# A change to a kernel

A Trainium2 kernel in raw Bass. Each change is traced through the code before it is run; then its result is given, and at the end why.

## The inputs

The reference program's inputs, by name, type and shape:

~~~text
L0_attn_x: float32 [8, 1024, 256]
L0_attn_W_in: float32 [768, 256]
L0_attn_W_out: float32 [256, 256]
L0_ffn_routing_W: float32 [8, 256]
L0_ffn_expert_bias: float32 [8]
L0_ffn_sW1: float32 [256, 128]
L0_ffn_sb1: float32 [128]
L0_ffn_sW2: float32 [128, 256]
L0_ffn_sb2: float32 [256]
L0_ffn_rW1: float32 [8, 256, 128]
L0_ffn_rb1: float32 [8, 128]
L0_ffn_rW2: float32 [8, 128, 256]
L0_ffn_rb2: float32 [8, 256]
L0_c: float32 [8, 256]
L0_wmod: float32 [256, 1536]
~~~

## The kernel

This version passes the check below. Parts that the changes do not touch are left out, as marked.

~~~python
import concourse.bass as bass
from concourse import mybir
from contextlib import ExitStack
import math
import numpy as np
B, S, D = 8, 1024, 256
P = 128
KD = D // P
H, DH = 16, 16
E = 8
NE = E + 1
K = 2
LOG1P = (2.0000000076817583, 0.666663216413768, 0.40024595230747134, 0.2796515774481493, 0.2815777836368378)
HID = 4 * D // E
CT = 512
NT = CT // P
CB = S // CT
NC = B * CB
ORDER = 6
ND = ORDER - 1
CLIP = 1.0 - 1e-6
HPH = H // KD
QS = 32
# ... lines 24 to 52 left out
    for (n, half), (g, r) in ROWS.items():
# ... lines 54 to 65 left out
def build(nc, x_d, w_in_d, w_out_d, rout_d, ebias_d, sw1_d, sb1_d, sw2_d, sb2_d,
# ... lines 67 to 71 left out
    EPS_LN, EPS_DEN = 1e-5, 1e-7
    ctx = ExitStack()
    with ctx:
        def sb(name, shape, dt=f32):
            return ctx.enter_context(nc.sbuf_tensor(name, shape, dt))
        def sem(name):
            return ctx.enter_context(nc.semaphore(name))
# ... lines 79 to 83 left out
        ident = cv["ident"]
# ... lines 85 to 108 left out
        stats = sb("stats", [P, 2, NT, 6])
        mean_var = sb("mean_var", [P, NT, 2])
        ms = sb("ms", [P, 2, 12, NT])
# ... lines 112 to 116 left out
        feat = sb("feat", [P, NF, KD, CT])
        K0, K1, Q0, Q1, V0, KS, KT3, KA, KT5, QSQ, QT3, QA, QT5, W = range(14)
        attn = feat[:, W + 1]
# ... lines 120 to 146 left out
        c_rows, silu_c, rt_rows = (slot(KT5, 3 * D)[:, n * D:(n + 1) * D] for n in range(3))
# ... lines 148 to 156 left out
        graw, gsign, gabs, gfull = tmp(2 * D), tmp(2 * D), tmp(2 * D), tmp(2 * D)
# ... lines 158 to 166 left out
        b1_rows, b1T, eb = tmp_late(HID), tmp_late(NE), tmp_late(1)
        rtF = tmp_late(KD * QS).rearrange("p (k e) -> p k e", k=KD)
        r2f, r2h, r2l = tmp_late(D), tmp_late(D), tmp_late(D)
        assert at_late[0] <= NG * CT and NT * D == KD * HID * (E // 2)
        tr = [ctx.enter_context(nc.psum_tensor(f"tr{k}", [P, CT], f32)) for k in range(2)]
        ring = [ctx.enter_context(nc.psum_tensor(f"ring{k}", [P, CT], f32)) for k in range(2)]
        cfb = ctx.enter_context(nc.psum_tensor("cfb", [P, CT], f32))
        misc = ctx.enter_context(nc.psum_tensor("misc", [P, CT], f32))
        acc = [ctx.enter_context(nc.psum_tensor(f"acc{k}", [P, 2, D], f32)) for k in range(2)]
        x_loaded = [sem(f"x_loaded{p}") for p in range(CB)]
        x1_stored = [sem(f"x1_stored{p}") for p in range(CB)]
# ... lines 178 to 188 stand in the diff
        high_ready = [sem(f"high{n}_ready") for n in range(2)]
        low_ready = [sem(f"low{n}_ready") for n in range(2)]
        ring_filled, ring_copied = sem("ring_filled"), sem("ring_copied")
# ... lines 192 to 194 left out
        odd_ready = sem("odd_ready")
        weighted = sem("values_weighted")
        weighted5 = sem("values_weighted_order_5")
        scanned = sem("prefix_sums")
        carried, kcarried = sem("carried"), sem("head_sums_carried")
# ... lines 200 to 206 stand in the diff
        inv_written, inv_spread = sem("inverse_written"), sem("inverse_spread")
        attn_ready = sem("attention_ready")
        projected = sem("projected")
        wo_ready = sem("w_out_gated")
        x1_ready = sem("x1_ready")
        logits_ready, logT_ready, log_tok = sem("logits"), sem("logits_copied"), sem("logits_by_token")
        log_parts = sem("logit_parts")
# ... lines 214 to 216 left out
        split_T, cf_ready = sem("combine_transposed"), sem("combine_rows")
        cf_written, cf_spread = sem("combine_written"), [sem(f"combine_spread{n}") for n in range(3)]
        hidw_ready = sem("hidden_weighted")
# ... lines 220 to 226 stand in the diff
        x_v = x_d.rearrange("b (c t p) d -> b c p t d", c=CB, p=P)
        o_v = out_d.rearrange("b (c t p) d -> b c p t d", c=CB, p=P)
        ALL = dict(norm=True, qkv=True, attn=True, second=True, ffn=True)
        def some(*names):
            return {k: k in names for k in ALL}
        FIRST = [(0, 0, some("norm", "qkv", "attn")), (0, 1, some("norm", "qkv", "attn", "second"))]
# ... lines 233 to 236 left out
        def number(i, p):
            return CB * i + p
        def is_last(i, p):
            return isinstance(i, int) and number(i, p) == CB * B - 1
        def later(i, p, n):
            return i + (p + n) // CB, (p + n) % CB
# ... lines 243 to 252 left out
        HALVES = ["k0", "k1", "q0", "q1", "v0", "v1"]
        CHUNK0 = {u: (k, k % 2) for k, u in enumerate(HALVES)}
        def ge(eng, s, value):
            if not isinstance(value, int) or value > 0:
                eng.wait_ge(s, value)
# ... lines 258 to 263 left out
        def gate(which):
            return gates[:, which:which + 1].to_broadcast([P, 2, D])
        def f(n):
            return feat[:, n]
        def bias_bank(m):
            return (acc[0][:, 0], cfb, acc[1][:, 0])[m // 2]
# ... lines 270 to 295 stand in the diff
            if n == 0:
                dve.wait_ge(x_loaded[p], 16 * (i + 1))
            src = xin_of(i, p) if n == 0 else x1[:, p]
            for t in range(NT):
                if n == 1:
# ... lines 301 to 306 stand in the diff
            for t in range(NT):
                last = nc.scalar.activation(ntok[:, t], xin_of(i, p)[:, t], ACT.Copy, accum_out=ms[:, 0, 0, t:t + 1])
            last.then_inc(sums_ready, 1)
        def token_means(pool, i, p):
            c = number(i, p) - CB
            pool.wait_ge(sums_ready, c + 1)
            nc.gpsimd.tensor_tensor(ms[:, 0, 1], ms[:, 0, 0], k_("-1/D", NT), ALU.mult).then_inc(means_ready, 1)
        def token_squares(act, i, p):
            act.wait_ge(means_ready, number(i, p) - CB + 1)
            act.sem_inc(squares_begun, 1)
# ... lines 317 to 320 left out
        def inv_std_of_squares(pool, i, p):
            c = number(i, p)
            n = c - CB
            pool.wait_ge(token_squares_ready, n + 1)
            pool.wait_ge(norm_ready[0], c)
            nc.gpsimd.tensor_tensor(ms[:, 0, 4], ms[:, 0, 2], k_("1/D", NT), ALU.mult).then_inc(var_steps, 1)
            pool.wait_ge(var_steps, 3 * n + 1)
            nc.gpsimd.tensor_tensor(ms[:, 0, 3], ms[:, 0, 4], k_("eps", NT), ALU.add).then_inc(var_steps, 1)
            pool.wait_ge(var_steps, 3 * n + 2)
            nc.gpsimd.tensor_tensor(ms[:, 0, 9], ms[:, 0, 3], k_("-half", NT), ALU.pow).then_inc(var_steps, 1)
            pool.wait_ge(var_steps, 3 * n + 3)
            nc.gpsimd.tensor_tensor(ms[:, 0, 11], ms[:, 0, 1], ms[:, 0, 9], ALU.mult).then_inc(rstd_ready[0], 1)
# ... lines 333 to 355 left out
        s_tr = sem("setup_transposed")
        s_silu, s_scT = sem("setup_silu"), sem("setup_scT")
        s_hi, s_mods, s_modps, s_gps, s_g1, s_g2 = (sem(f"setup_{n}") for n in (
            "high_parts", "mods", "mod_products", "gate_products", "gate_sign", "gate_abs"))
        s_late_mods, s_bqkv, s_graw = sem("late_mod_products"), sem("setup_qkv_biases"), sem("gates_copied")
        s_woutT, s_scaled = sem("w_out_transposed"), sem("late_mods")
        s_bias, s_b1T, s_r2 = sem("setup_bias_products"), sem("setup_b1T"), sem("setup_r2")
        s_winT, s_rtT, s_wo, s_pow = sem("setup_winT"), sem("setup_rtT"), sem("setup_wo"), sem("setup_exponents")
        with nc.Block() as block:
            @block.sync
            def _(sp):
# ... lines 367 to 384 left out
            def _(pool):
# ... lines 386 to 396 left out
            def _(act):
                act.dma_start(c_rows[0:B, :], c_d).then_inc(in_c, 16)
                act.dma_start(const[:, :], const_d).then_inc(in_const, 16)
                act.dma_start(wmod_a, wmod_d[:, 0:2 * D].rearrange("(k p) n -> p k n", p=P)).then_inc(in_wmod, 16)
                act.dma_start(rt_rows[0:E, :], rout_d).then_inc(in_small, 16)
                act.dma_start(b1_rows[0:1, :], sb1_d.rearrange("(a h) -> a h", a=1)).then_inc(in_small, 16)
                act.dma_start(b1_rows[1:NE, :], rb1_d).then_inc(in_small, 16)
# ... lines 404 to 406 left out
                for m in range(6):
                    act.wait_ge(s_tr, 2 + m)
# ... lines 409 to 411 left out
                    last.then_inc(s_winT, 1)
                act.wait_ge(s_winT, 6)
                nc.scalar.activation(winH[:, :, :], winT, ACT.Copy).then_inc(s_hi, 1)
                normalise_first(act, 0, 0)
            @block.vector
            def _(dve):
# ... lines 418 to 423 stand in the diff
                mp = misc[:, 0:2 * KD * B].rearrange("p (v k b) -> p v k b", v=2, k=KD)
                for v in range(2):
                    last = nc.vector.tensor_scalar(mods[:, v], mp[:, v], float(v % 2), None, ALU.add)
                last.then_inc(s_mods, 1)
            @block.tensor
            def _(pe):
# ... lines 430 to 433 left out
                last.then_inc(s_tr, 1)
                pe.wait_ge(in_win, 16)
                for m in range(6):
                    if m >= 2:
                        pe.wait_ge(s_winT, m - 1)
# ... lines 439 to 441 left out
                    last.then_inc(s_tr, 1)
                pe.wait_ge(in_wmod, 16)
                pe.wait_ge(s_scT, 1)
                for v in range(2):
                    for ch in range(KD):
                        o = (v * KD + ch) * B
                        for k in range(KD):
                            last = nc.tensor.matmul(misc[:, o:o + B], wmod_a[:, k, v * D + ch * P:v * D + (ch + 1) * P],
# ... lines 450 to 459 stand in the diff
            def store_x1(i, p):
                sp.wait_ge(x1_ready, 2 * number(i, p) + 2)
                sp.dma_start(o_v[i, p], x1[:, p]).then_inc(x1_stored[p], 16)
            def load_gate(i, which):
                sp.dma_start(gates[:, which], gate_rows[i, which * D:(which + 1) * D].partition_broadcast(P)) \
                    .then_inc(gate_loaded[which], 16)
            def spread_inverse(i, p):
# ... lines 467 to 469 left out
                sp.wait_ge(added[0], 16 * (c + 1))
                sp.wait_ge(inv_written, 16 * (c + 1))
                for k in range(KD):
                    rows = inv_rows[k * HPH:(k + 1) * HPH].unsqueeze(1).to_broadcast([HPH, DH, CT])
                    sp.dma_start(attn[:, k], rows).then_inc(inv_spread, 16)
            def spread_weights(i, p):
# ... lines 476 to 481 left out
                for n, (a, b) in enumerate(((0, 1), (1, NW))):
                    sp.dma_start(cfw[:, a:b], cf_rows[a:b].partition_broadcast(P)).then_inc(cf_spread[n], 16)
            def spread_last_weights(i, p):
                c = number(i, p)
                sp.wait_ge(hidw_ready, E * c + E - NW)
# ... lines 487 to 495 stand in the diff
                if loads or i < B:
                    spread_inverse(i, p)
                if number(i, p) and number(i, p) <= CB * B:
                    spread_weights(*later(i, p, -1))
                if i < B and not is_last(i, p):
# ... lines 501 to 506 stand in the diff
                load(sp, 1, p)
            sp.wait_ge(s_g2, 1)
            sp.dma_start(gate_rows, gfull[0:B, :]).then_inc(in_gates, 16)
            sp.wait_ge(in_gates, 16)
            for p in range(CB):
# ... lines 512 to 520 left out
            for h in range(2):
                sp.wait_ge(out_added, h + 1)
                sp.dma_start(o_v[B - 1, CB - 1][:, 2 * h:2 * h + 2], fin[:, 2 * h:2 * h + 2]).then_inc(last_stored, 16)
            sp.wait_ge(x1_stored[0], 16 * B)
            sp.wait_ge(stored[0], 16 * B)
            sp.wait_ge(x1_stored[CB - 1], 16 * (B - 1))
            sp.wait_ge(stored[CB - 1], 16 * (B - 1))
            sp.wait_ge(last_stored, 2 * 16)
        @block.gpsimd
        def _(pool):
            g = nc.gpsimd
            def weigh_order_5(i, p):
# ... lines 533 to 538 stand in the diff
                if n < 2:
                    pool.wait_ge(products, ND * c + 2 * n + 2)
                else:
                    pool.wait_ge(added[0], 16 * c + 16)
                    pool.wait_ge(added[1], 16 * c + 16)
                into, of = ((W, W + 1), (W + 4, W + 3), (W, W + 4))[n]
                pool.sem_inc(sum_begun, 1)
                g.dma_start(f(into), f(of), accum_op=ALU.add).then_inc(added[n], 16)
            def exps(i, p):
                c = number(i, p)
                pool.wait_ge(log_parts, NLOG * c + 4)
                ge(pool, soft_steps, NSOFT * c)
                g.tensor_tensor(best[:, U].rearrange("p t k -> p (t k)"), k_("e", NT * K),
                                best[:, NEG].rearrange("p t k -> p (t k)"), ALU.pow).then_inc(exp_ready, 1)
            def scores(i, p):
                c = number(i, p)
                pool.wait_ge(soft_steps, NSOFT * c + NSOFT)
                ge(pool, cf_steps, NCF * c)
                b = best[:, AC].rearrange("p t k -> p (t k)")
                g.tensor_tensor(b, best[:, PL].rearrange("p t k -> p (t k)"), k_("half", NT * K),
                                ALU.pow).then_inc(score_ready, 1)
# ... lines 560 to 580 left out
            def add_to_output(i, p):
                pool.wait_ge(x1_stored[p], 16 * (i + 1))
                pool.wait_ge(ffn_gated, 2 * number(i, p) + 2)
                g.dma_start(o_v[i, p], fin[:, :, :], accum_op=ALU.add).then_inc(stored[p], 16)
            def scale_wo(i):
                pool.wait_ge(gate_loaded[0], 16 * (i + 1))
                if isinstance(i, int) and i == 0:
                    pool.wait_ge(s_wo, 2)
# ... lines 589 to 631 stand in the diff
            for i, p, st in FIRST:
                step(i, p, st)
            with pool.Fori(1, B - 1) as i:
                for p in range(CB):
                    step(i, p, ALL)
            for i, p, st in LAST:
                step(i, p, st)
        @block.scalar
        def _(act):
            a = nc.scalar
            def highs(n, i, p):
                c = number(i, p)
                for k in range(KD):
                    act.wait_ge(transposed[n], 2 * c + k + 1)
                    out = n1H[:, k] if n == 0 else n2H[:, p, k]
                    a.activation(out, tr[k][:, :], ACT.Copy,
                                 scale=col(mods[:, 2 * n + 1, k], i)).then_inc(high_ready[n], 1)
            def copy_qkv(i, p, use, half):
                at, bank = use[half]
                m = HALVES.index(half)
                act.wait_ge(ring_filled, at + 1)
                if m >= 4:
                    ge(act, weighted, (ND - 1) * number(i, p))
                    ge(act, weighted5, number(i, p))
                a.activation(feat[:, (K0 + p, Q0 + p, V0)[m // 2], m % 2], ring[bank][:, :], ACT.Identity,
                             bias=col(bqkv[:, (2, 3, 0, 1, 4, 5)[m]], i)).then_inc(ring_copied, 1)
            def square(i, p, q, which):
                c = number(i, p)
                x, s, qa, qb = ((K0 + p, KS, KA, KT5), (Q0 + p, QSQ, QA, QT5))[q]
                if which == 0:
                    act.wait_ge(clipped, 2 * c + q + 1)
                    ge(act, summed, 2 * c - 1 + q)
                    if q == 0:
                        ge(act, weighted, (ND - 1) * c)
                        ge(act, weighted5, c)
                    else:
                        ge(act, products, ND * c)
                    a.activation(f(s), f(x), ACT.Square).then_inc(squares, 1)
                else:
                    act.wait_ge(squares, 6 * c + 3 * q + 1)
                    a.activation(f((qa, qb)[which - 1]), f(s), ACT.Square,
                                 bias=cv["biases"][:, which - 1:which]).then_inc(squares, 1)
# ... lines 674 to 684 left out
            def hidden(i, p, use, e):
# ... lines 686 to 689 left out
                a.activation(hid[:, e % NG], ring[bank][:, :], ACT.Silu,
                             bias=b1row[:, e:e + 1]).then_inc(ring_copied, 1)
# ... lines 692 to 696 left out
            def combine_rows(i, p):
                c = number(i, p)
                act.wait_ge(split_T, c + 1)
                ge(act, cf_written, 16 * c)
                a.activation(cfT[QS:SPL + E, :], misc[QS:SPL + E, :], ACT.Copy).then_inc(cf_ready, 1)
                a.activation(cfR[:, :], misc[0:SPL, :], ACT.Copy).then_inc(cf_ready, 1)
            def step(i, p, st):
                use = ring_of(i, p, st)
                nxt, prev, exp = later(i, p, 1), later(i, p, -1), later(i, p, -2)
                qkv, attn_, second, ffn = st["qkv"], st["attn"], st["second"], st["ffn"]
                def silu(e):
                    if ffn:
                        hidden(*exp, use, e)
# ... lines 710 to 727 stand in the diff
                    copy_logits(*prev)
                copy("q1")
                silu(3)
                silu(4)
                if st["norm"]:
                    token_sums(act, *later(i, p, 2))
                    token_squares(act, *later(i, p, 2))
                silu(5)
                copy("v0")
                copy("v1")
                silu(6)
                if qkv:
                    for which in range(3):
# ... lines 741 to 748 stand in the diff
                    for which in range(3):
# ... lines 750 to 755 stand in the diff
                a.activation(w1H[:, 1:NE], w1f_routed, ACT.Copy).then_inc(s_hi, 1)
            def late_copies():
                act.wait_ge(s_gps, 1)
                a.activation(graw[0:B], acc[0][0:B].rearrange("p g d -> p (g d)"), ACT.Copy).then_inc(s_graw, 1)
                act.wait_ge(s_woutT, 1)
                for m in range(2):
                    a.activation(wo[:, :, m * P:(m + 1) * P], acc[1][:, m].rearrange("p (k c) -> p k c", k=KD),
# ... lines 763 to 780 stand in the diff
                if number(i, p) == 1:
                    act.wait_ge(late_biases, 2)
                step(i, p, st)
            with act.Fori(1, B - 1) as i:
                for p in range(CB):
# ... lines 786 to 789 left out
        def _(dve):
            v = nc.vector
            def lows(n, i, p):
                c = number(i, p)
                for k in range(KD):
                    dve.wait_ge(high_ready[n], 2 * c + k + 1)
                    hi = n1H[:, k] if n == 0 else n2H[:, p, k]
                    out = n1L[:, k] if n == 0 else n2L[:, p, k]
                    v.scalar_tensor_tensor(out=out, in0=tr[k][:, :], scalar=col(mods[:, 2 * n + 1, k], i),
                                           in1=hi.bitcast(f32), op0=ALU.mult, op1=ALU.subtract).then_inc(low_ready[n], 1)
            def clip(i, p, use, q):
                dve.wait_ge(ring_copied, use[("k1", "q1")[q]][0] + 1)
                x = (K0, Q0)[q] + p
                v.tensor_scalar(f(x), f(x), CLIP, -CLIP, ALU.min, ALU.max).then_inc(clipped, 1)
            def odd(i, p, q):
                c = number(i, p)
                x, s, t3, t5 = ((K0 + p, KS, KT3, KT5), (Q0 + p, QSQ, QT3, QT5))[q]
                dve.wait_ge(squares, 6 * c + 3 * q + 3)
                if q == 0:
                    ge(dve, summed, 2 * c)
                v.scalar_tensor_tensor(out=f(t3), in0=f(s), scalar=-0.75, in1=f(x),
                                       op0=ALU.add, op1=ALU.mult).then_inc(odd_ready, 1)
                v.scalar_tensor_tensor(out=f(t5), in0=f(t5), scalar=-0.078125, in1=f(x),
                                       op0=ALU.add, op1=ALU.mult).then_inc(odd_ready, 1)
# ... lines 814 to 816 left out
            def weigh(i, p, j):
                c = number(i, p)
                n = BY_WEIGHT[j]
                val = f(V0)
                if j == 1:
                    ge(dve, projected, 2 * c)
                if j == 0:
                    v.tensor_tensor(f(W), f(K0 + p), val, ALU.mult).then_inc(weighted, 1)
                elif n == 1 or n == 3:
                    v.scalar_tensor_tensor(out=f(W + n), in0=f(KS if n == 1 else KA), scalar=-0.5 if n == 1 else -0.125,
                                           in1=val, op0=ALU.add, op1=ALU.mult).then_inc(weighted, 1)
                else:
                    dve.wait_ge(odd_ready, 4 * c + 1)
                    v.tensor_tensor(f(W + n), f(KT3), val, ALU.mult).then_inc(weighted, 1)
            def prefix(i, p, j):
                c = number(i, p)
                n = ORDERS[j]
                if n < 4:
                    dve.wait_ge(weighted, (ND - 1) * c + BY_WEIGHT.index(n) + 1)
                else:
                    dve.wait_ge(weighted5, c + 1)
                if p:
                    dve.wait_ge(carried, NCARRY * i + CARRIED[n])
                for h in range(KD):
                    last = v.tensor_tensor_scan(feat[:, W + n, h], zero[:, 0:1].to_broadcast([P, CT]), feat[:, W + n, h],
                                                carry[:, n, h:h + 1] if p else 0.0, ALU.add, ALU.add)
                last.then_inc(scanned, 1)
# ... lines 844 to 863 left out
            def den_key_sums(i, p):
# ... lines 865 to 869 left out
                v.tensor_tensor_scan(prod[:, :], cv["kshift"].to_broadcast([P, CT]), tr[0][:, :],
                                     kcarry[:, :] if p else 0.0, ALU.add, ALU.add).then_inc(ksum_ready, 1)
            def den_products(i, p):
# ... lines 873 to 878 left out
                v.tensor_tensor(prod[:, :], tr[1][:, :], prod[:, :], ALU.mult).then_inc(prod_ready, 1)
            def invert(i, p):
                c = number(i, p)
                dve.wait_ge(den_ready, c + 1)
                v.tensor_scalar(denom[:, 0], misc[:, 0:TB], EPS_DEN, None, ALU.add).then_inc(den_eps, 1)
                dve.wait_ge(den_eps, c + 1)
                v.reciprocal(denom[:, 1], denom[:, 0]).then_inc(den_inv, 1)
# ... lines 886 to 893 stand in the diff
                dve.wait_ge(inv_spread, 32 * (c + 1))
                for k in range(KD):
                    v.tensor_tensor(attn[:, k], feat[:, W, k], attn[:, k], ALU.mult).then_inc(attn_ready, 1)
            def residual(i, p):
                c = number(i, p)
                ge(dve, x1_stored[p], 16 * i)
                for h in range(2):
                    dve.wait_ge(projected, 2 * c + h + 1)
                    v.tensor_tensor(x1[:, p, 2 * h:2 * h + 2], tr[h][:, :].rearrange("p (t d) -> p t d", t=2),
                                    xin_of(i, p)[:, 2 * h:2 * h + 2], ALU.add).then_inc(x1_ready, 1)
            def logit_parts(i, p):
# ... lines 905 to 910 left out
                v.tensor_reduce(lg, terms, AX.X, ALU.add).then_inc(log_parts, 1)
# ... lines 912 to 928 left out
            def softplus(i, p):
# ... lines 930 to 952 left out
            def combine_weights(i, p):
                c = number(i, p)
                dve.wait_ge(score_ready, c + 1)
                ge(dve, split_T, c)
                for k in range(K):
                    v.scalar_tensor_tensor(out=route[:, (C0, C1)[k]], in0=route[:, RANK], scalar=float(k),
                                           in1=best[:, AC, :, k:k + 1].to_broadcast([P, NT, E]),
                                           op0=ALU.is_equal, op1=ALU.mult).then_inc(cf_steps, 1)
                dve.wait_ge(cf_steps, NCF * c + 2)
                v.tensor_tensor(cf, route[:, C0], route[:, C1], ALU.add).then_inc(cf_steps, 1)
# ... lines 963 to 967 left out
            def output(i, p):
                c = number(i, p)
                dve.wait_ge(expert_done, NE * c + NE)
                dve.wait_ge(gate_loaded[1], 16 * (i + 1))
                ge(dve, stored[1 - p], 16 * (i + p))
                for h in range(2):
                    v.tensor_tensor(fin[:, 2 * h:2 * h + 2], acc[h][:, :, :], gate(1), ALU.mult).then_inc(ffn_gated, 1)
            def last_output(i, p):
                dve.wait_ge(gate_loaded[1], 16 * (i + 1))
                dve.wait_ge(stored[1 - p], 16 * (i + p))
                for h in range(2):
                    rows = fin[:, 2 * h:2 * h + 2]
                    dve.wait_ge(bank_done, h + 1)
                    v.tensor_tensor(rows, acc[h][:, :, :], gate(1), ALU.mult).then_inc(ffn_gated, 1)
                    dve.wait_ge(ffn_gated, 2 * number(i, p) + h + 1)
                    v.tensor_tensor(rows, rows, x1[:, p, 2 * h:2 * h + 2], ALU.add).then_inc(out_added, 1)
            def step(i, p, st):
                use = ring_of(i, p, st)
                nxt, prev, exp, after2 = later(i, p, 1), later(i, p, -1), later(i, p, -2), later(i, p, 2)
                norm, qkv, attn_, second, ffn = (st[k] for k in ("norm", "qkv", "attn", "second", "ffn"))
                def expert(e):
                    if ffn:
                        weigh_hidden(*exp, use, e)
# ... lines 991 to 1032 stand in the diff
                if qkv:
# ... lines 1034 to 1040 stand in the diff
                    prefix(i, p, 4)
                expert(7)
                if attn_:
# ... lines 1044 to 1055 stand in the diff
                m = (2, 0, 4)[n]
                v.tensor_copy(bqkv[:, m:m + 2], bias_bank(m)[:, 0:2 * B].rearrange("p (m b) -> p m b", m=2)) \
# ... lines 1058 to 1065 stand in the diff
                v.tensor_tensor(rt[:, :, 1], rtF, rt[:, :, 0].bitcast(f32), ALU.subtract).then_inc(s_rtT, 1)
            def late_mods():
                dve.wait_ge(s_late_mods, 1)
                mp = misc[:, 192:192 + 2 * KD * B].rearrange("p (v k b) -> p v k b", v=2, k=KD)
                for n in range(2):
                    last = v.tensor_scalar(mods[:, 2 + n], mp[:, n], float(n), None, ALU.add)
                last.then_inc(s_scaled, 1)
            def low_weights():
                dve.wait_ge(s_hi, 2)
                nc.vector.tensor_tensor(w1L[:, 0], w1f[0], w1H[:, 0].bitcast(f32), ALU.subtract).then_inc(late_weights, 1)
                nc.vector.tensor_tensor(w1L[:, 1:NE], w1f_routed, w1H[:, 1:NE].bitcast(f32),
                                        ALU.subtract).then_inc(late_weights, 1)
            def second_bias_rows():
# ... lines 1079 to 1081 left out
                nc.vector.tensor_tensor(r2l[0:SPL, :], r2f[0:SPL, :], r2[:, :].bitcast(f32), ALU.subtract).then_inc(s_r2, 1)
                nc.vector.tensor_scalar(r2h[0:SPL, :], r2[:, :].bitcast(f32), cv["rowmask"][0:SPL, 0:1], None,
                                        ALU.mult).then_inc(s_r2, 1)
                dve.wait_ge(s_r2, 3)
                nc.vector.scalar_tensor_tensor(out=r2[:, :], in0=r2l[0:SPL, :], scalar=cv["rowmask"][0:SPL, 1:2],
                                               in1=r2h[0:SPL, :], op0=ALU.mult, op1=ALU.add).then_inc(s_r2, 1)
            def biases_out():
                dve.wait_ge(late_products, 1)
                v.tensor_tensor(b1.rearrange("p b m -> p m b"), cfb[:, 0:NE * B].rearrange("p (m b) -> p m b", m=NE),
                                b1T.unsqueeze(2).to_broadcast([P, NE, B]), ALU.add).then_inc(late_biases, 1)
                v.tensor_scalar(blog[0:E, :], cfb[0:E, 128:128 + B], eb[0:E, :], None, ALU.add).then_inc(late_biases, 1)
            routing_weights()
            lows(0, 0, 0)
            qkv_biases(0)
            low_weights()
            qkv_biases(1)
# ... lines 1098 to 1103 stand in the diff
            for i, p, st in FIRST:
                step(i, p, st)
                if number(i, p) == 0:
# ... lines 1107 to 1117 left out
        def _(pe):
            mm = nc.tensor.matmul
            def transposes(n, i, p, behind_norm=False):
                c = number(i, p)
                pe.wait_ge(norm_ready[n], c + 1)
# ... lines 1123 to 1205 left out
            def combine_by_expert(i, p, behind_attn):
                c = number(i, p)
                pe.wait_ge(split_steps, NSPLIT * c + NSPLIT)
                if behind_attn:
                    pe.wait_ge(den_eps, c + 2)
                else:
                    pe.wait_ge(log_parts, NLOG * c + 1)
                nc.tensor.transpose(misc[:, 0:P], split[:, 0:2].rearrange("p t j -> p (t j)"), ident)
                for t in range(1, NT):
                    last = nc.tensor.transpose(misc[0:P // 2, t * P:(t + 1) * P], split[:, t], ident)
                last.then_inc(split_T, 1)
            def expert_up(i, p, use, e):
                at, bank = use[f"e{e}"]
                pe.wait_ge(ring_copied, at - 1)
                split_product(ring[bank][:, :], halves(w1H[:, e]), halves(w1L[:, e]),
                              halves(n2H[:, p]), halves(n2L[:, p])).then_inc(ring_filled, 1)
# ... lines 1222 to 1248 left out
            def step(i, p, st):
                use = ring_of(i, p, st)
                nxt, prev, exp = later(i, p, 1), later(i, p, -1), later(i, p, -2)
                qkv, attn_, second, ffn = st["qkv"], st["attn"], st["second"], st["ffn"]
                def expert(e):
                    if ffn:
                        if e + 2 < NE:
                            expert_up(*exp, use, e + 2)
                        if e <= E - 3 or not is_last(*exp):
                            expert_down(*exp, use, e)
                        elif e == E:
# ... lines 1260 to 1269 stand in the diff
                if second:
                    transposes(1, *prev, behind_norm=qkv)
                if qkv:
                    for half in HALVES[:3]:
                        project(*nxt, use, half)
# ... lines 1275 to 1286 left out
                if qkv:
                    project(*nxt, use, "v0")
                    project(*nxt, use, "v1")
                expert(4)
                if attn_:
                    denominators(i, p)
# ... lines 1293 to 1305 stand in the diff
                        last = mm(bias_bank(m)[:, m % 2 * B:(m % 2 + 1) * B], winT[:, k, m * P:(m + 1) * P],
                                  mods[:, 0, k], start=(k == 0), stop=(k == KD - 1))
                last.then_inc(s_bias, 1)
            def late_products_of_mods():
                pe.wait_ge(in_wmod_b, 32)
                gcols = [wmod_b[k].rearrange("p (s n) -> p s n", s=4)[:, 0:4:3] for k in range(KD)]
                pe.wait_ge(s_bqkv, 3)
# ... lines 1313 to 1327 left out
            def bias_products():
                pe.wait_ge(s_scaled, 1)
                pe.wait_ge(in_w1, 32)
                for e in range(NE):
                    for k in range(KD):
                        mm(cfb[:, e * B:(e + 1) * B], w1f[e][:, k], mods[:, 2, k], start=(k == 0), stop=(k == KD - 1))
# ... lines 1334 to 1344 stand in the diff
                project(0, 0, CHUNK0, half)
            for i, p, st in FIRST:
                step(i, p, st)
# ... lines 1348 to 1376 left out
~~~

## The check

Each version is built for the chip and then run in the instruction-level simulator with its race detector on. The run must end, and the outputs must be finite and agree with the reference within bounds. A version can fail by a data race, a semaphore race, a deadlock, NaN or inf, wrong values, a read of memory that it has not written, or a refusal by the build. The simulator fills memory that was never written with NaN and refuses most reads of bytes that still belong to an earlier tile.

## Change 1, to the kernel above

~~~diff
--- before.py
+++ after.py
@@ -178,11 +178,10 @@
         stored = [sem(f"stored{p}") for p in range(CB)]
         sums_ready, means_ready, token_squares_ready = sem("token_sums"), sem("token_means"), sem("token_squares")
         var_steps = sem("variance_steps")
-        aggregate_begun, aggregated, mean_var_ready, second_pow = (
-            sem(f"second_{n}") for n in ("aggregate_begun", "aggregated", "mean_var", "pow"))
+        aggregate_begun, aggregated, mean_var_ready, std_pow = (
+            [sem(f"norm{n}_{what}") for n in range(2)] for what in ("aggregate_begun", "aggregated", "mean_var", "pow"))
         sums_begun, squares_begun, norm_begun = (sem(f"{n}_begun") for n in ("token_sums", "token_squares", "normalisation"))
         stats_ready = [sem(f"stats{n}_ready") for n in range(2)]
-        mv_steps = [sem(f"mean_var{n}_steps") for n in range(2)]
         rstd_ready = [sem(f"rstd{n}_ready") for n in range(2)]
         norm_ready = [sem(f"normalised{n}") for n in range(2)]
         transposed = [sem(f"transposed{n}") for n in range(2)]
@@ -200,7 +199,7 @@
         products = sem("order_products")
         added = [sem(f"orders_added{n}") for n in range(3)]
         sum_begun = sem("order_sums_begun")
-        numerator = sem("numerator")
+        numerator, first_sum = sem("numerator"), sem("first_chunk_orders_added")
         summed = sem("head_sums")
         ksum_ready, prod_ready = sem("key_prefix_sums"), sem("denominator_products")
         den_ready, den_eps, den_inv = sem("denominators"), sem("denominators_eps"), sem("denominators_inverse")
@@ -220,7 +219,7 @@
         expert_done, bank_done = sem("expert_done"), sem("bank_done")
         out_added, last_stored = sem("output_added"), sem("last_stored")
         ffn_gated = sem("ffn_gated")
-        NLOG, NSOFT, NCF, NSPLIT, NMV = 7, 10, 3, 7, 9
+        NLOG, NSOFT, NCF, NSPLIT = 7, 10, 3, 7
         late_products, late_biases, late_weights = (sem(f"late_{n}") for n in ("bias_products", "biases", "weights"))
         b1_row = sem("expert_biases_of_row")
         gate_loaded = [sem("ga_loaded"), sem("gb_loaded")]
@@ -270,26 +269,6 @@
         def k_(what, n):
             at = PC.index(what)
             return pool_c[:, at:at + 1].to_broadcast([P, n])
-        def inv_std(pool, n, i, p):
-            c = number(i, p)
-            pool.wait_ge(stats_ready[n], c + 1)
-            ge(pool, norm_ready[n], c)
-            m0, m1, s0, s1 = (stats[:, n, :, k] for k in (1, 4, 2, 5))
-            t = lambda k: ms[:, n, k]
-            nc.gpsimd.tensor_tensor(t(1), m0, m1, ALU.subtract).then_inc(mv_steps[n], 1)
-            nc.gpsimd.tensor_tensor(t(2), s0, s1, ALU.add).then_inc(mv_steps[n], 1)
-            nc.gpsimd.tensor_tensor(t(0), m0, m1, ALU.add).then_inc(mv_steps[n], 1)
-            pool.wait_ge(mv_steps[n], NMV * c + 2)
-            nc.gpsimd.tensor_tensor(t(6), t(1), t(1), ALU.mult).then_inc(mv_steps[n], 1)
-            nc.gpsimd.tensor_scalar(t(7), t(2), 4.0 / D, 4.0 * EPS_LN, ALU.mult, ALU.add).then_inc(mv_steps[n], 1)
-            pool.wait_ge(mv_steps[n], NMV * c + 5)
-            nc.gpsimd.tensor_tensor(t(8), t(6), t(7), ALU.add).then_inc(mv_steps[n], 1)
-            nc.gpsimd.tensor_scalar(t(10), t(0), -1.0, None, ALU.mult).then_inc(mv_steps[n], 1)
-            pool.wait_ge(mv_steps[n], NMV * c + 6)
-            nc.gpsimd.tensor_tensor(t(3), t(8), k_("-half", NT), ALU.pow).then_inc(mv_steps[n], 1)
-            pool.wait_ge(mv_steps[n], NMV * c + 8)
-            nc.gpsimd.tensor_tensor(t(9), t(3), t(3), ALU.add).then_inc(mv_steps[n], 1)
-            nc.gpsimd.tensor_tensor(t(11), t(10), t(3), ALU.mult).then_inc(rstd_ready[n], 1)
         def token_stats(dve, n, i, p):
             c = number(i, p)
             ge(dve, rstd_ready[n], c)
@@ -301,6 +280,23 @@
                     dve.wait_ge(x1_ready, 2 * c + 1 + t // 2)
                 last = nc.vector.bn_stats(stats[:, n, t], src[:, t])
             last.then_inc(stats_ready[n], 1)
+        def token_mean_var(dve, n, i, p):
+            c = number(i, p)
+            dve.wait_ge(stats_ready[n], c + 1)
+            dve.sem_inc(aggregate_begun[n], 1)
+            for t in range(NT):
+                last = nc.vector.bn_aggr(mean_var[:, t], stats[:, n, t])
+            last.then_inc(aggregated[n], 1)
+            dve.wait_ge(aggregated[n], c + 1)
+            nc.vector.tensor_scalar(ms[:, n, 8], mean_var[:, :, 1], EPS_LN, None, ALU.add).then_inc(mean_var_ready[n], 1)
+            nc.vector.tensor_scalar(ms[:, n, 10], mean_var[:, :, 0], -1.0, None, ALU.mult).then_inc(mean_var_ready[n], 1)
+        def inv_std(pool, n, i, p):
+            c = number(i, p)
+            pool.wait_ge(mean_var_ready[n], 2 * c + 2)
+            ge(pool, norm_ready[n], c)
+            nc.gpsimd.tensor_tensor(ms[:, n, 9], ms[:, n, 8], k_("-half", NT), ALU.pow).then_inc(std_pow[n], 1)
+            pool.wait_ge(std_pow[n], c + 1)
+            nc.gpsimd.tensor_tensor(ms[:, n, 11], ms[:, n, 10], ms[:, n, 9], ALU.mult).then_inc(rstd_ready[n], 1)
         def token_sums(act, i, p):
             act.wait_ge(x_loaded[p], 16 * (i + 1))
             act.sem_inc(sums_begun, 1)
@@ -418,6 +414,7 @@
                 dve.wait_ge(s_tr, 1)
                 nc.vector.tensor_copy(scT, tr[0][:, 0:KD * B].rearrange("p (k b) -> p k b", k=KD)).then_inc(s_scT, 1)
                 token_stats(dve, 0, 0, 0)
+                token_mean_var(dve, 0, 0, 0)
                 dve.wait_ge(s_hi, 1)
                 nc.vector.tensor_tensor(winL[:, :, :], winT, winH[:, :, :].bitcast(f32), ALU.subtract)
                 dve.wait_ge(s_modps, 1)
@@ -450,10 +447,11 @@
                                                     scT[:, k], start=(k == 0), stop=(k == KD - 1))
                 last.then_inc(s_modps, 1)
                 pe.wait_ge(in_small, 4 * 16)
+                pe.wait_ge(s_winT, 6)
                 for k in range(KD):
-                    nc.tensor.transpose(tr[1][:, 64 + k * E:64 + (k + 1) * E], rt_rows[0:E, k * P:(k + 1) * P],
+                    nc.tensor.transpose(ring[1][:, 64 + k * E:64 + (k + 1) * E], rt_rows[0:E, k * P:(k + 1) * P],
                                         ident[0:E, 0:E])
-                nc.tensor.transpose(tr[1][:, 128:128 + NE], b1_rows[0:NE, :], ident[0:NE, 0:NE]).then_inc(s_tr, 1)
+                nc.tensor.transpose(ring[1][:, 128:128 + NE], b1_rows[0:NE, :], ident[0:NE, 0:NE]).then_inc(s_tr, 1)
         block = ctx.enter_context(nc.Block())
         @block.sync
         def _(sp):
@@ -487,9 +485,8 @@
                 sp.dma_start(cfw[:, 0:E - NW], cf_rows[NW:E].partition_broadcast(P)).then_inc(cf_spread[2], 16)
             def step(i, p, gb, loads):
                 if p == 0:
-                    if loads or i < B:
-                        ge(sp, wo_ready, i)
-                        load_gate(i, 0)
+                    if i == 0:
+                        load_gate(0, 0)
                     if gb:
                         ge(sp, ffn_gated, 2 * number(i - 1, 0))
                         load_gate(i - 1, 1)
@@ -501,6 +498,9 @@
                     store_x1(i, p)
                 if loads:
                     load(sp, i + 2, p)
+                if p == CB - 1 and i + 1 < B:
+                    sp.wait_ge(wo_ready, i + 1)
+                    load_gate(i + 1, 0)
                 if number(i, p) and number(i, p) <= CB * B:
                     spread_last_weights(*later(i, p, -1))
             for p in range(CB):
@@ -533,6 +533,7 @@
                 c = number(i, p)
                 pool.wait_ge(odd_ready, 4 * c + 2)
                 ge(pool, numerator, c)
+                pool.wait_ge(weighted, (ND - 1) * c + 2)
                 g.tensor_tensor(f(W + 4), f(KT5), f(V0), ALU.mult).then_inc(weighted5, 1)
             def add_orders(i, p, n):
                 c = number(i, p)
@@ -589,43 +590,31 @@
                 ge(pool, projected, 2 * number(i, 0))
                 ga = gates[:, 0:1].to_broadcast([P, KD, D])
                 g.tensor_tensor(wo_g[:, :, :], wo[:, :, :], ga, ALU.mult).then_inc(wo_ready, 1)
-            def clip_gates():
-                pool.wait_ge(s_graw, 1)
-                g.tensor_scalar(gsign[0:B], graw[0:B], 0.0, 2.0, ALU.is_ge, ALU.mult).then_inc(s_g1, 1)
-                pool.wait_ge(s_g1, 1)
-                g.tensor_scalar(gsign[0:B], gsign[0:B], -1.0, None, ALU.add).then_inc(s_g1, 1)
-                pool.wait_ge(s_g1, 2)
-                g.tensor_tensor(gabs[0:B], graw[0:B], gsign[0:B], ALU.mult).then_inc(s_g1, 1)
-                pool.wait_ge(s_g1, 3)
-                g.tensor_scalar(gabs[0:B], gabs[0:B], 0.25, None, ALU.max).then_inc(s_g1, 1)
-                pool.wait_ge(s_g1, 4)
-                g.tensor_tensor(gfull[0:B], gsign[0:B], gabs[0:B], ALU.mult).then_inc(s_g2, 1)
             def step(i, p, st):
                 first = isinstance(i, int) and number(i, p) == 0
                 if st["second"]:
                     inv_std(pool, 1, *later(i, p, -1))
                 if st["attn"]:
-                    weigh_order_5(i, p)
-                    if first:
-                        clip_gates()
-                    elif p == 0:
+                    if not first:
+                        weigh_order_5(i, p)
+                    if p == 0 and not first:
                         scale_wo(i)
                     add_orders(i, p, 0)
                     if first:
                         scale_wo(i)
                 if st["norm"]:
                     token_means(pool, *later(i, p, 2))
+                if st["attn"]:
+                    add_orders(i, p, 1)
+                if st["norm"]:
+                    inv_std_of_squares(pool, *later(i, p, 2))
                 if st["second"]:
                     exps(*later(i, p, -1))
+                if st["attn"] and not first:
+                    add_orders(i, p, 2)
+                if st["second"]:
                     scores(*later(i, p, -1))
-                if st["attn"]:
-                    add_orders(i, p, 1)
-                if st["second"]:
                     split_weights(*later(i, p, -1))
-                if st["norm"]:
-                    inv_std_of_squares(pool, *later(i, p, 2))
-                if st["attn"]:
-                    add_orders(i, p, 2)
                 if st["ffn"] and not is_last(*later(i, p, -2)):
                     add_to_output(*later(i, p, -2))
             inv_std(pool, 0, 0, 1)
@@ -710,18 +699,18 @@
                 def copy(half):
                     if qkv:
                         copy_qkv(*nxt, use, half)
+                silu(0)
                 if qkv:
                     highs(0, *nxt)
-                silu(0)
                 if second:
                     for t in range(NT):
                         normalise_second(act, *prev, t)
                 silu(1)
                 silu(2)
+                if second:
+                    highs(1, *prev)
                 if attn_:
                     scale_even(i, p)
-                if second:
-                    highs(1, *prev)
                 for half in HALVES[:3]:
                     copy(half)
                 if second:
@@ -741,8 +730,6 @@
                         square(*nxt, 0, which)
                 silu(7)
                 silu(8)
-                if second:
-                    combine_rows(*prev)
                 if st["norm"]:
                     normalise_first(act, *later(i, p, 2))
                 if qkv:
@@ -750,6 +737,8 @@
                         square(*nxt, 1, which)
                 if p == 1 and (not isinstance(i, int) or i < B):
                     row_biases(i, use if ffn else None)
+                if second:
+                    combine_rows(*prev)
             def high_weights():
                 act.wait_ge(in_w1, 32)
                 a.activation(w1H[:, 0], w1f[0], ACT.Copy)
@@ -763,18 +752,21 @@
                                  ACT.Copy).then_inc(s_wo, 1)
             highs(0, 0, 0)
             high_weights()
-            for n, half in enumerate(HALVES[:4]):
-                if n % 2 == 0:
-                    act.wait_ge(s_bqkv, n // 2 + 1)
-                copy_qkv(0, 0, CHUNK0, half)
+            act.wait_ge(s_bqkv, 1)
+            copy_qkv(0, 0, CHUNK0, "k0")
+            copy_qkv(0, 0, CHUNK0, "k1")
             square(0, 0, 0, 0)
+            act.wait_ge(s_bqkv, 2)
+            copy_qkv(0, 0, CHUNK0, "q0")
+            square(0, 0, 0, 1)
+            copy_qkv(0, 0, CHUNK0, "q1")
+            square(0, 0, 0, 2)
             act.wait_ge(s_bqkv, 3)
             copy_qkv(0, 0, CHUNK0, "v0")
-            square(0, 0, 0, 1)
+            square(0, 0, 1, 0)
             copy_qkv(0, 0, CHUNK0, "v1")
-            square(0, 0, 0, 2)
-            for which in range(3):
-                square(0, 0, 1, which)
+            square(0, 0, 1, 1)
+            square(0, 0, 1, 2)
             normalise_first(act, 0, 1)
             late_copies()
             for i, p, st in FIRST:
@@ -886,8 +878,28 @@
             def finish_numerator(i, p):
                 c = number(i, p)
                 dve.wait_ge(products, ND * c + ND)
-                dve.wait_ge(added[2], 16 * c + 16)
+                dve.wait_ge(added[2], 16 * c)
                 v.tensor_tensor(f(W), f(W), f(W + 2), ALU.add).then_inc(numerator, 1)
+            def finish_first_numerator():
+                dve.wait_ge(added[0], 16)
+                dve.wait_ge(added[1], 16)
+                v.tensor_tensor(f(W), f(W), f(W + 4), ALU.add).then_inc(first_sum, 1)
+                dve.wait_ge(products, ND)
+                dve.wait_ge(first_sum, 1)
+                v.tensor_tensor(f(W), f(W), f(W + 2), ALU.add).then_inc(numerator, 1)
+            def weigh_first_order_5():
+                dve.wait_ge(odd_ready, 2)
+                v.tensor_tensor(f(W + 4), f(KT5), f(V0), ALU.mult).then_inc(weighted5, 1)
+            def clip_gates():
+                dve.wait_ge(s_graw, 1)
+                v.tensor_scalar(gsign[0:B], graw[0:B], 0.0, 2.0, ALU.is_ge, ALU.mult).then_inc(s_g1, 1)
+                dve.wait_ge(s_g1, 1)
+                v.tensor_scalar(gsign[0:B], gsign[0:B], -1.0, None, ALU.add).then_inc(s_g1, 1)
+                dve.wait_ge(s_g1, 2)
+                v.tensor_tensor(gabs[0:B], graw[0:B], gsign[0:B], ALU.mult).then_inc(s_g1, 1)
+                dve.wait_ge(s_g1, 3)
+                v.scalar_tensor_tensor(out=gfull[0:B], in0=gabs[0:B], scalar=0.25, in1=gsign[0:B],
+                                       op0=ALU.max, op1=ALU.mult).then_inc(s_g2, 1)
             def divide(i, p):
                 c = number(i, p)
                 dve.wait_ge(numerator, c + 1)
@@ -991,42 +1003,49 @@
                 if second:
                     residual(*prev)
                     token_stats(dve, 1, *prev)
-                if qkv:
-                    lows(0, *nxt)
-                if attn_:
-                    odd(i, p, 1)
+                    token_mean_var(dve, 1, *prev)
+                first = isinstance(i, int) and number(i, p) == 0
+                start_up = isinstance(i, int) and number(i, p) <= 1
+                if first:
                     weigh(i, p, 0)
                     weigh(i, p, 1)
+                    odd(i, p, 1)
+                    weigh_first_order_5()
                     prefix(i, p, 0)
-                if isinstance(i, int) and number(i, p) == 0:
+                    lows(0, *nxt)
                     late_mods()
+                    clip_gates()
+                else:
+                    if qkv:
+                        lows(0, *nxt)
+                    if attn_:
+                        odd(i, p, 1)
+                        weigh(i, p, 0)
+                        weigh(i, p, 1)
+                    if second:
+                        lows(1, *prev)
+                    if attn_:
+                        prefix(i, p, 0)
                 expert(1)
-                if second:
-                    lows(1, *prev)
-                if attn_:
-                    weigh(i, p, 2)
                 expert(2)
                 if attn_:
                     prefix(i, p, 1)
                     carry_over(i, p, 0)
+                    weigh(i, p, 2)
                     order_product(i, p, 0)
                     order_product(i, p, 1)
                 expert(3)
-                if second:
-                    logit_parts(*prev)
                 if attn_:
                     weigh(i, p, 3)
                     prefix(i, p, 2)
                     prefix(i, p, 3)
                 expert(4)
-                if second:
-                    softplus(*prev)
                 if attn_:
                     carry_over(i, p, 1)
                     order_product(i, p, 2)
                     order_product(i, p, 3)
                 if second:
-                    combine_weights(*prev)
+                    logit_parts(*prev)
                 if attn_:
                     den_key_sums(i, p)
                     den_products(i, p)
@@ -1034,7 +1053,11 @@
                     clip(*nxt, use, 0)
                     clip(*nxt, use, 1)
                 expert(5)
-                if attn_:
+                if attn_ and start_up:
+                    invert(i, p)
+                if second:
+                    softplus(*prev)
+                if attn_ and not start_up:
                     invert(i, p)
                 expert(6)
                 if attn_:
@@ -1044,12 +1067,19 @@
                     carry_over(i, p, 2)
                     order_product(i, p, 4)
                 expert(8)
+                if second:
+                    combine_weights(*prev)
+                if first:
+                    finish_first_numerator()
+                elif attn_:
+                    finish_numerator(i, p)
+                if first:
+                    odd(*nxt, 0)
                 if attn_:
-                    finish_numerator(i, p)
                     divide(i, p)
                 if ffn:
                     (last_output if is_last(*exp) else output)(*exp)
-                if qkv:
+                if qkv and not first:
                     odd(*nxt, 0)
             def qkv_biases(n):
                 dve.wait_ge(s_bias, n + 1)
@@ -1058,8 +1088,8 @@
                     .then_inc(s_bqkv, 1)
             def routing_weights():
                 dve.wait_ge(s_tr, 8)
-                v.tensor_copy(rtF[:, :, 0:E], tr[1][:, 64:64 + KD * E].rearrange("p (k e) -> p k e", k=KD)).then_inc(s_rtT, 1)
-                v.tensor_copy(b1T, tr[1][:, 128:128 + NE]).then_inc(s_b1T, 1)
+                v.tensor_copy(rtF[:, :, 0:E], ring[1][:, 64:64 + KD * E].rearrange("p (k e) -> p k e", k=KD)).then_inc(s_rtT, 1)
+                v.tensor_copy(b1T, ring[1][:, 128:128 + NE]).then_inc(s_b1T, 1)
                 dve.wait_ge(s_rtT, 1)
                 v.tensor_copy(rt[:, :, 0], rtF).then_inc(s_rtT, 1)
                 dve.wait_ge(s_rtT, 2)
@@ -1098,6 +1128,7 @@
             clip(0, 0, CHUNK0, 0)
             qkv_biases(2)
             token_stats(dve, 0, 0, 1)
+            token_mean_var(dve, 0, 0, 1)
             clip(0, 0, CHUNK0, 1)
             second_bias_rows()
             odd(0, 0, 0)
@@ -1260,10 +1291,11 @@
                             last_experts_by_bank(*exp)
                 if isinstance(i, int) and number(i, p) == 0:
                     late_products_of_mods()
+                if ffn:
+                    expert_up(*exp, use, 0)
                 if qkv:
                     transposes(0, *nxt)
                 if ffn:
-                    expert_up(*exp, use, 0)
                     expert_up(*exp, use, 1)
                     second_biases(*exp)
                 expert(0)
@@ -1293,13 +1325,13 @@
                 expert(5)
                 expert(6)
                 expert(7)
-                if second:
-                    combine_by_expert(*prev, attn_)
                 expert(8)
                 if isinstance(i, int) and number(i, p) == 0:
                     bias_products()
                 if attn_:
                     project_out(i, p)
+                if second:
+                    combine_by_expert(*prev, attn_)
             def qkv_bias_products(ms):
                 for m in ms:
                     for k in range(KD):
@@ -1334,11 +1366,11 @@
                 for k in range(KD):
                     last = mm(cfb[0:E, 128:128 + B], rtF[:, k, 0:E], mods[:, 2, k], start=(k == 0), stop=(k == KD - 1))
                 last.then_inc(late_products, 1)
-            pe.wait_ge(s_b1T, 1)
             transposes(0, 0, 0)
             qkv_bias_products((2, 3))
             project(0, 0, CHUNK0, "k0")
             qkv_bias_products((0, 1))
+            pe.wait_ge(s_b1T, 1)
             project(0, 0, CHUNK0, "k1")
             qkv_bias_products((4, 5))
             for half in HALVES[2:]:
~~~

### Trace

1. Hunks in order.
   - Semaphores: `aggregate_begun, aggregated, mean_var_ready, std_pow` become pairs; `mv_steps` and `NMV` go; `first_sum` is new.
   - `inv_std` is rewritten. `token_mean_var` on VectorE uses `bn_aggr` into `mean_var`, then `ms[:, n, 8]` and `ms[:, n, 10]`.
   - The first block calls `token_mean_var(dve, 0, 0, 0)`. Setup transposes move from `tr[1]` to `ring[1]`, behind `s_winT` 6.
   - Sync queue: gate 0 of row i+1 loads at the end of p = 1, behind `wo_ready`.
   - GpSimd: `weigh_order_5` gains a `weighted` wait and is skipped for chunk 0; `clip_gates` leaves; `add_orders`, `exps` and `scores` are reordered, with sum 2 skipped for chunk 0.
   - ScalarE step: `silu(0)`, `highs(1)` and `combine_rows` move. ScalarE setup: `q0`, `q1`, `v0`, `v1` copies are re-interleaved with the `square` calls.
   - VectorE: `finish_first_numerator`, `weigh_first_order_5` and `clip_gates` are added; the step is reordered with a `first` branch.
   - `routing_weights` reads `ring[1]`; setup gains `token_mean_var(dve, 0, 0, 1)`.
   - TensorE: `expert_up` 0, `combine_by_expert` and the `s_b1T` wait move.

2. Statistics. `token_mean_var` waits `stats_ready[n]` at c+1, aggregates four tiles, then waits `aggregated[n]` at c+1 before reading `mean_var`. `inv_std` waits `mean_var_ready[n]` at 2c+2, which both increments are needed to reach. For norm 0 only chunks 0 and 1 use it, and later chunks use sums. `mean_var` is shared by n = 0 and n = 1. All its readers and writers are on VectorE, and the readers are separated from the next `bn_aggr` by `token_stats`, whose wait on `rstd_ready[n]` applies per n. For chunk 0 of norm 1, the preceding readers belong to setup and finished before `mean_var_ready[0]` reached 4. That count feeds `inv_std` of chunk 1, `normalise_first(act, 0, 1)` and the rest of the start-up. No fault is established here.

3. Setup transposes in `ring[1]`. The first writer of `ring[1]` in the second block is the `k1` projection (`CHUNK0["k1"]` is bank 1). `pe.wait_ge(s_b1T, 1)` stands directly before it. `routing_weights` copies `rtF` and then `b1T`, and the latter increments `s_b1T`. The two copies run in order on VectorE, and the projection is behind the second. `rt_rows` and `b1_rows` arrive under `in_small` 64. Closed by the moved wait.

4. `added[2]`. Chunk 0 skips `add_orders(i, p, 2)`, so after chunk c the semaphore holds 16c. `finish_numerator` now waits `16 * c`: 16 for chunk 1, 32 for chunk 2, 240 for chunk 15. `finish_first_numerator` waits 16 on `added[0]` and `added[1]`, adds W+4 into W, waits `first_sum`, then adds W+2 after `products` 5. The sums agree.

5. `weighted5` is incremented by VectorE for chunk 0 and by GpSimd later. Could chunk 1's increment come before chunk 0's? GpSimd waits `ge(pool, numerator, 1)`. VectorE posts that after `prefix` has waited `weighted5` at 1. Ordered.

6. VectorE's `first` branch starts with `weigh(i, p, 0)`, which was behind `odd(i, p, 1)`. Its body for j = 0 is `v.tensor_tensor(f(W), f(K0 + p), val, ALU.mult)` with `val = f(V0)`. It has no wait of its own. Which earlier VectorE wait covers the ScalarE copies of `v0` and `v1` into `feat[:, V0]`?

   Removed cover: `odd(i, p, 1)` waits `squares` at 6·0 + 3 + 3 = 6. The sixth square is the last ScalarE square of chunk 0, after both V copies. It now comes after `weigh` 0 and `weigh` 1.

   Remaining cover: `clip(0, 0, CHUNK0, 1)` waits `ring_copied` at 3 + 1 = 4, meaning k0, k1, q0, q1. `v0` is copy 5 and `v1` is copy 6, so this does not reach them. `odd(0, 0, 0)` waits `squares` at 3.

7. Where is the third square in each version? Before the change ScalarE issued: square(0,0), copy `v0`, square(0,1), copy `v1`, square(0,2). The third increment therefore followed both V copies, and `squares` ≥ 3 ordered them. After the change the order is k0, k1, square(0,0), q0, square(0,1), q1, square(0,2), then `act.wait_ge(s_bqkv, 3)`, `v0`, square(1,0), `v1`, square(1,1), square(1,2). The third increment now precedes both V copies. The second cover is lost as well.

8. Could anything else between stand for it? VectorE setup ends with `second_bias_rows()` and `odd(0, 0, 0)`, and the loop over FIRST follows. At chunk 0 `second` and `ffn` are false, so `residual`, the statistics and `expert` issue nothing before `weigh`. `weigh` 1 adds only `ge(dve, projected, 0)`, which is no wait. `qkv_biases(2)` posts `s_bqkv` 3, which ScalarE consumes; that orders VectorE before the V copies, not after them. The opening lines of `second_bias_rows` are left out; the printed part concerns `r2` and `s_r2`. In-order execution on VectorE cannot order a write by ScalarE: the Trainium skill's overview says engines run in parallel and synchronise only through semaphores.

   Timing does not help either. After square 3 ScalarE has copy `v0`, a 1024-element square and copy `v1` to run, while VectorE has two `odd` operations before its read. Which comes first is a matter of speed, and no semaphore fixes it. So `weigh(0, 0, 0)` reads V0 unordered with ScalarE's writes. The read of `weigh` 1 has the same fault. `weigh_first_order_5` stands after `odd(i, p, 1)`, so it is covered by `squares` 6.

9. Steady chunks. In the `else` branch `odd(i, p, 1)` still precedes `weigh` 0, so `squares` 6c+6 covers V0. The fault is limited to chunk 0.

10. Possible cycles. `clip_gates` on VectorE waits `s_graw`, from `late_copies` on ScalarE, which waits `s_gps` from TensorE's `late_products_of_mods`, behind `s_bqkv` 3 in setup. VectorE's `lows(0, *nxt)` before it needs `highs`, after `late_copies`, and transposes after the late products. No cycle shows. `combine_by_expert` now follows `project_out`; VectorE issues `combine_weights` before `divide`, and GpSimd's `scores` needs `exps` and `softplus`, both earlier. Gate reload: `load_gate(i + 1, 0)` waits `wo_ready` i+1, posted in row i. No cycle there.

11. Weighing. The statistics, bank and count moves close on printed lines. The V0 read in chunk 0 lost its orderings: `lows(0, *nxt)` and `odd(i, p, 1)` moved behind it, and the third square moved ahead of the V copies. The memory is an SBUF tensor, the writer ScalarE and the reader VectorE, so the detector is expected to report a data race at the first `weigh`. If VectorE ran ahead, a read of unwritten V0 is the secondary form.

Verdict before the run: it fails with a data race (chance of passing: 5 in 100).

### Result

The version failed with a data race.

~~~text
RaceCondition: Single-core race (core 0)
READ(feat) without proper synchronization with prior op WRITE(feat) which is Activation instruction #37, but this READ is only synchronized with Activation instructions through #36.
Prior Instruction I-1025 : ACT Activation wait:S[ring_filled]>=5 out=[dt.float32@feat_set+4096:[[18432, 128], [1, 512]]] in=[dt.float32@ring0_set:[[512, 128], [1, 512]], dt.float32@bqkv_set+32:[[48, 128], [1, 1]], 1, 0] func=ActivationFunctionType.Identity  update:S[ring_copied]++1
Current Instruction I-1916 : DVE TensorTensor out=[dt.float32@feat_set+13312:[[18432, 128], [1, 1024]]] in=[dt.float32@feat_set:[[18432, 128], [1, 1024]], dt.float32@feat_set+4096:[[18432, 128], [1, 1024]]] op=AluOpType.mult  update:S[values_weighted]++1
~~~

## Trying a fix

Steps 6 to 8: writer I-1025, `ring_filled>=5`, is the `v0` copy into `feat` +4096, half 0 of V0; reader I-1916 is `weigh(0, 0, 0)`. Activation #36 is the third square. A wait for six `ring_copied` counts covers both V halves and keeps the early weighing.

~~~diff
--- before.py
+++ after.py
@@ -1008,4 +1008,5 @@
                 start_up = isinstance(i, int) and number(i, p) <= 1
                 if first:
+                    dve.wait_ge(ring_copied, CHUNK0["v1"][0] + 1)
                     weigh(i, p, 0)
                     weigh(i, p, 1)
~~~

`CHUNK0["v1"][0] + 1` is 6, and ScalarE posts the six copies in order, so both V halves precede `weigh` 0, `weigh` 1 and `weigh_first_order_5`. Later `ring_copied` increments come from the same queue behind those six. No cycle is added: the V copies need `s_bqkv` 3, posted earlier by VectorE, and the projections. The remaining risk is a second fault in the many moved queues, some of whose waits stand in lines left out. Chance of passing: 72 in 100.

The patched version passed the check.

The run confirms that six `ring_copied` counts order both V0 halves before chunk 0's reads, and that no second fault shows in the simulator; the patched version was not run on a chip. The patch cures the fault. `weigh` 0 reads both halves, so it adds no needless order, and the early weighing stays.

## Why change 1 failed

The Trainium skill's overview gives the deciding rule: engines run in parallel and synchronise only through semaphores, so a count orders only the instruction that posts it and what is already ordered before that instruction, on its own engine or on another that it waited for. Before the change waits in three places protected the read: `lows(0, *nxt)` came first and waits `high_ready[0]` at 3 and 4, counts that ScalarE's `highs(0, *nxt)` posts behind both V copies; `odd(i, p, 1)` came next, still ahead of the read, and waits `squares` at 6; and `odd(0, 0, 0)` waits `squares` at 3, a count that `square(0, 0, 0, 2)` then posted behind both V copies. Without that cover a chip could multiply unwritten or partly written V0; this was not run on a chip.

The trace in hindsight. The forecast was right. Steps 6 and 7 decided it together, and step 8 ruled out the remaining printed waits. Step 8 leaned on the unprinted opening of `second_bias_rows`; the message settles that doubt, because VectorE was ordered only through #36. The pass of the patched version settles, for the simulator, the open doubts of steps 2 and 10 about `mean_var` and cycles. The same fault named at `weigh` 1 was not separately reported; the wait of 6 covers it too. The unwritten-read form in step 11 was not seen in either run.

To carry over. When work is re-interleaved on an engine that posts a count, or a consumer on another engine is moved ahead of a wait, list the writes that each semaphore count now covers, because a count such as `squares` 3 can keep its value and lose the copies it used to stand behind.
